# A change to a kernel

A Trainium2 kernel in raw Bass. Each change is traced through the code before it is run; then its result is given, and at the end why.

## The inputs

From the reference program:

~~~python
kernel_name = 'mk_cond_resid_d4_seqx_r4_4a1b00'
~~~

The reference program's inputs, by name, type and shape:

~~~text
x: float32 [64, 64, 1024]
itok_B_0_7: int32 [64]
itok_B_0_15: int32 [64]
itok_B_4_50: int32 [64]
itok_B_0_23: int32 [64]
L0_cond_W: float32 [1024, 1024]
L0_cond_Wr: float32 [8, 1024]
L0_cond_A: float32 [8, 16, 1024]
L0_cond_B: float32 [8, 1024, 16]
L1_cond_weights: float32 [16, 64, 64]
L2_cond_A: float32 [64, 1024, 16]
L2_cond_B: float32 [64, 16, 1024]
L3_cond_W: float32 [1024, 1024]
L3_cond_b: float32 [1024]
L3_cond_lora_As: float32 [32, 1024, 16]
L3_cond_lora_Bs: float32 [32, 16, 1024]
~~~

## The kernel

This version passes the check below. Parts that the changes do not touch are left out, as marked.

~~~python
import numpy as np
import concourse.bass as bass
from concourse import mybir
from contextlib import ExitStack
P = 128
TOKENS = 128
HALF = 512
STRASSEN = 416
S_ORDER = (0, 2, 1, 3)
def at(i, n):
    return i == n
def build(nc, x, stat, mov, a0, wr, wc, u3, u2k, d3k, bias3, lang_ids, ids, out):
    F32, F32R, I32, U32 = mybir.dt.float32, mybir.dt.float32r, mybir.dt.int32, mybir.dt.uint32
    ACT = mybir.ActivationFunctionType
    ALU = mybir.AluOpType
    TILES, _, KB, _ = x.shape
    D = KB * P
    EXPERTS = wr.shape[2]
    TB = wc.shape[1]
    BT = TOKENS // TB
    RANK = u2k.shape[3]
    BR = BT * RANK
    ER = EXPERTS * RANK
    HL = ER + EXPERTS
    MD = 2 * BR
# ... lines 26 to 28 left out
    hi, lo = 0, 1
    PASSES = ((hi, hi), (lo, hi), (hi, lo))
    M0_BLOCKS, B0_BLOCK, U2_BLOCKS = list(range(KB)), KB, list(range(KB + 1, 2 * KB + 1))
    D_CHUNKS, M3_CHUNKS = (0, 1, 2), (3, 4)
    TOGETHER, HALF_KB = 2, KB // 2
    M0_FIRST = M0_BLOCKS[HALF_KB:] + M0_BLOCKS[:HALF_KB]
    M0_BY_TWO = [s + h for s in range(HALF_KB) for h in (0, HALF_KB)]
    GROUPS = [(c, s) for c in D_CHUNKS for s in M0_FIRST + [B0_BLOCK]]
    GROUPS += [(3, s) for s in U2_BLOCKS + [B0_BLOCK] + M0_BLOCKS]
    GROUPS += [(4, s) for s in M0_BY_TWO + U2_BLOCKS + [B0_BLOCK]]
    G = len(GROUPS)
    FIRST = [min(g for g in range(G) if GROUPS[g][0] == c) for c in range(5)]
    LAST = [max(g for g in range(G) if GROUPS[g][0] == c) for c in range(5)]
    PER = HALF // RANK
    ROW = (KB + 1) * RANK
    RAW_AT, FULL = 2 * ROW, 2 * ROW + KB * RANK
    RING, BANKS = 4, 4
    STORES = 8
    SH = STRASSEN
    PL = D - 2 * SH
    PH = PL // 2
    SEGMENTS = {3: ((slice(0, PH), 0), (slice(PH, HALF), PL)), 4: ((slice(0, PH), PH), (slice(PH, HALF), PL + SH))}
    def stat_adds(g):
        return sum(GROUPS[n][1] in M0_BLOCKS for n in range(g + 1))
    def stats(g):
        return g - TOGETHER + 1
    def slot_loads(g):
        return g // RING + (1 if g % RING >= TOGETHER else 0)
    def halves(g, h):
        return h * TOGETHER + g + 1
    def piece(c, k):
        return c * KB + k
    def diagonal(c, k):
        parts = []
        for cols, first in SEGMENTS.get(c, ()):
            low, high = max(first, k * P), min(first + cols.stop - cols.start, (k + 1) * P)
            if low < high:
                parts.append((slice(cols.start + low - first, cols.start + high - first), slice(low - k * P, high - k * P)))
        return parts
    def mov_adds(c, k):
        return sum(len(diagonal(n // KB, n % KB)) for n in range(piece(c, k) + 1))
    def pieces_at(g):
        return [(c + 1, g - FIRST[c]) for c in range(4) if FIRST[c] <= g < FIRST[c] + KB]
    U3_FIRST, U3_UNITS = 1, 2 * NE3 * RANK // P
    OWN_FIRST, OWN = FIRST[3] + KB + 1, PER // 4
    def u3_at(g):
        return [g - U3_FIRST] if U3_FIRST <= g < U3_FIRST + U3_UNITS else []
    def tu_unit(g):
        c, s = GROUPS[g]
        return U3_UNITS + (c - M3_CHUNKS[0]) * KB + s - U2_BLOCKS[0]
    UNITS = U3_UNITS + 2 * KB
    def rows_stored(q):
        return sum(32 if n < U3_UNITS else 64 for n in range(q % 2, q + 1, 2))
    HL_AT = FIRST[3] + KB + 3
    M_DONE = FIRST[4] + len(M0_BLOCKS) - 1
    def combined(g):
        if FIRST[4] + 3 <= g <= FIRST[4] + KB + 1 and (g - FIRST[4]) % 2:
            return [(g - FIRST[4] - 3) // 2]
        return []
    MD_AT, P_AT, WCOLS = HL, HL + MD, HL + MD + PL
    YCOLS = MD + D
    YE = (0, MD + PL, MD + PL + SH, YCOLS)
    Y = [slice(a, b) for a, b in zip(YE, YE[1:])]
    OW = [b - a for a, b in zip(YE, YE[1:])]
    OK = [slice(MD if n == 0 else 0, OW[n]) for n in range(3)]
    OX = [slice(max(0, YE[n] - MD), YE[n + 1] - MD) for n in range(3)]
    YP, YL, YR = Y
    X0_AT, X1_AT, OWN_AT, S12_AT = [(G - 4 + n) % RING for n in range(4)]
    PAIRS = TILES // 2
    t2 = nc.dram_tensor("t2", (NE2, P, FULL), F32R, kind="Internal").ap()
    t3 = nc.dram_tensor("t3", (NE3, P, FULL), F32R, kind="Internal").ap()
    tu2 = nc.dram_tensor("tu2", (NE2, RANK, 2, D), F32R, kind="Internal").ap()
    tu3 = nc.dram_tensor("tu3", (NE3, RANK, 2, D), F32R, kind="Internal").ap()
    ctx = ExitStack()
    with ctx:
        def sb(name, shape, dt=F32):
            return ctx.enter_context(nc.sbuf_tensor(name, shape, dt))
        def pair(name, shape):
            return [sb(f"{name}_hi", shape, F32R), sb(f"{name}_lo", shape, F32R)]
        def raw_lo(name, shape):
            with nc.sbuf_tensor(f"{name}_raw", shape, F32) as raw:
                pass
            return raw, sb(f"{name}_lo", shape, F32R)
        def split_pair(name, shape):
            raw, lower = raw_lo(name, shape)
            return raw, [sb(f"{name}_hi", shape, F32R), lower]
        EVEN = 32
        sb("even_w", [P, EVEN])
        with ExitStack() as stages:
            md_a = stages.enter_context(nc.sbuf_tensor("md_a", [P, PER, 2 * ROW], F32R))
            md_b = stages.enter_context(nc.sbuf_tensor("md_b", [P, PER, 2 * ROW], F32R))
        mdst = [md_a, md_b, md_a]
        ROOM = (SH + 2 * EVEN - 1) // (2 * EVEN) * 2 * EVEN
        HALF_W = [P, HALF_KB, ROOM]
        kept_bytes = 2 * (KB * WCOLS + 3 * HALF_KB * ROOM) * 4
        gap_bytes = 8 * HALF_KB * ROOM * 4 - 2 * KB * HALF * 4
        assert (kept_bytes + gap_bytes) % (8 * EVEN) == 0
        assert 0 <= gap_bytes and 2 * PER * 2 * ROW * 4 <= kept_bytes + gap_bytes
        with ExitStack() as chunks:
            def chunk(name):
                with nc.sbuf_tensor(f"{name}_raw", [P, KB, HALF], F32) as raw:
                    pass
                lower = chunks.enter_context(nc.sbuf_tensor(f"{name}_lo", [P, KB, HALF], F32R))
                upper = chunks.enter_context(nc.sbuf_tensor(f"{name}_hi", [P, KB, HALF], F32R))
                return raw, [upper, lower]
            chunks.enter_context(nc.sbuf_tensor("before", [P, (kept_bytes + gap_bytes) // 4], F32))
            raw_b, chunk_b = chunk("chunk_b")
            raw_a, chunk_a = chunk("chunk_a")
        mraw, mchunk = [raw_a, raw_b], [chunk_a, chunk_b]
        w_raw, w = split_pair("w", [P, KB, WCOLS])
        def own(v):
            return v[:, :, 0:SH]
        def half_split(name):
            raw, both = split_pair(name, HALF_W)
            return own(raw), [own(v) for v in both]
        B11, B21, B22 = [[own(v) for v in pair(name, HALF_W)] for name in ("B11", "B21", "B22")]
        T1raw, T1 = half_split("T1")
        T2raw, T2 = half_split("T2")
        T3raw, T3 = half_split("T3")
        T4raw, T4 = half_split("T4")
        with ExitStack() as late:
            def late_sb(name, shape, dt=F32):
                return late.enter_context(nc.sbuf_tensor(name, shape, dt))
            yraw, y = [], []
            for n in range(2):
                with nc.sbuf_tensor(f"y{n}_raw", [P, YCOLS], F32) as raw:
                    pass
                yraw.append(raw)
                lower = late_sb(f"y{n}_lo", [P, YCOLS], F32R)
                y.append([late_sb(f"y{n}_hi", [P, YCOLS], F32R), lower])
            up2_wide = late_sb("up2", [P, BR + D], F32R)
            up3 = late_sb("up3", [P, D], F32R)
            outb = late_sb("outb", [P, D])
            part1 = late_sb("part1", [P, SH])
            part2 = late_sb("part2", [P, SH])
            late_bytes = (4 * YCOLS + BR + 3 * D + 2 * SH) * 4
        up2 = up2_wide[:, BR:BR + D]
        hole_a = sb("hole_a", [P, max(2 * KB * HALF, (late_bytes + 8 * EVEN - 1) // (8 * EVEN) * 2 * EVEN)])
        sraw, st = [], []
        for n in range(RING):
            if at(n, OWN_AT):
                with ExitStack() as own:
                    u2s = own.enter_context(nc.sbuf_tensor("u2s", [P, KB, 2, BT, RANK], F32R))
                    d3m = own.enter_context(nc.sbuf_tensor("d3m", [P, KB, 2, BT, RANK], F32R))
                    bias_row = own.enter_context(nc.sbuf_tensor("bias_row", [P, D], F32))
            raw, both = split_pair(f"stat{n}", [P, KB, P])
            sraw.append(raw)
            st.append(both)
        rraw, rst = [], []
        for n in range(2):
            raw, both = split_pair(f"rows{n}", [P, HALF])
            rraw.append(raw)
            rst.append(both)
        x0raw, x0, x1raw, x1 = sraw[X0_AT], st[X0_AT], sraw[X1_AT], st[X1_AT]
        upper, lower = slice(0, HALF_KB), slice(HALF_KB, KB)
        def blocks(rows):
            return rows[:, :].rearrange("p (k t) -> p k t", k=HALF_KB)
        Sraw = [sraw[S12_AT][:, upper, :], sraw[S12_AT][:, lower, :], blocks(rraw[0]), blocks(rraw[1])]
        S = [[st[S12_AT][n][:, upper, :] for n in (hi, lo)], [st[S12_AT][n][:, lower, :] for n in (hi, lo)],
             [blocks(rst[0][n]) for n in (hi, lo)], [blocks(rst[1][n]) for n in (hi, lo)]]
        A11, A12 = [v[:, upper, :] for v in x0], [v[:, lower, :] for v in x0]
        A22 = [v[:, lower, :] for v in x1]
        b03 = pair("b03", [P, YCOLS])
        mdraw = sb("mdraw", [P, 2 * BT, FULL], F32R)
        ident = sb("ident", [P, P])
        mixraw = sb("mixraw", [P, P])
        mixid, mix = zip(*[split_pair(f"mix{n}", [P, P]) for n in range(2)])
        IDS_ROWS = 32
        ids_sb = sb("ids_sb", [3 * IDS_ROWS, TILES * BT], I32)
        iota_e = sb("iota_e", [P, EXPERTS])
        rbias = sb("rbias", [P, TILES, EXPERTS])
        va = sb("va", [2 * BR, BR])
        vhi = sb("vhi", [BR, BR])
        vlo = sb("vlo", [BR, BR])
        vsum = [sb(f"vsum{n}", [BR, BR]) for n in range(2)]
        vrows = sb("vrows", [BR, BR, 2, 2], F32R)
        vturned = sb("vturned", [P, BR])
        udb = [sb(f"udb{n}", [P, BR], F32R) for n in range(3)]
        h2stack = sb("h2stack", [P, BT, RANK, 2, 2], F32R)
        h3stack = sb("h3stack", [P, BT, RANK, 2, 2], F32R)
        h2T = sb("h2T", [P, TOKENS], F32R)
        h3T = sb("h3T", [P, TOKENS], F32R)
        with ExitStack() as setup:
            lang_sb = setup.enter_context(nc.sbuf_tensor("lang_sb", [P, TILES * BT], I32))
            lang_f = setup.enter_context(nc.sbuf_tensor("lang_f", [P, TILES], F32))
        hg = sb("hg", [P, EXPERTS, RANK])
        hgT = [pair("hgTa", [P, TOKENS]), pair("hgTb", [P, TOKENS])]
        lg = sb("lg", [P, EXPERTS])
        top = sb("top", [P, 8])
        topi = sb("topi", [P, 8], U32)
        topf = sb("topf", [P, 2])
        gdiff = sb("gdiff", [P, 1])
        gexp = sb("gexp", [P, 1])
        gden = sb("gden", [P, 1])
        grec = sb("grec", [P, 1])
        gw = sb("gw", [P, 2])
        gsel = sb("gsel", [P, 2, EXPERTS])
        gates = sb("gates", [P, EXPERTS])
        def bank(name):
            return ctx.enter_context(nc.psum_tensor(name, [P, HALF], F32))
        ps_d = [bank(f"ps_d{n}") for n in range(3)]
        ps_w = bank("ps_w")
        ps_o = [bank(f"ps_o{n}") for n in range(3)]
        ps_s = bank("ps_s")
        ps_hgT, ps_h2T, ps_h3T = ps_s[:, 0:TOKENS], ps_s[:, TOKENS:2 * TOKENS], ps_s[:, 2 * TOKENS:3 * TOKENS]
        ps_ud = ps_s[0:2 * BR, 3 * TOKENS:3 * TOKENS + 2 * BR]
        ps_g = [*ps_o, ps_s]
        ps_x = ps_d[1]
        TURN_B, TURN_A = TILES - 2, TILES - 1
        up2_b, up3_b = [v[:, :, :].rearrange("p k t -> p (k t)")[:, 0:D] for v in (x0[hi], mdraw)]
        outb_b = x0raw[:, :, :].rearrange("p k t -> p (k t)")
        def plain_bank(t):
            return ps_d[0] if (t // 2 + t) % 2 == 0 else ps_d[2]
        def out_bank(turn, n):
            if at(turn, TURN_B):
                return (plain_bank(TILES - 1), plain_bank(TILES - 2), ps_x)[n]
            return ps_o[n]
        def sem(name):
            return ctx.enter_context(nc.semaphore(name))
# ... lines 248 to 271 left out
        dve_va, dve_vparts, dve_vsum, dve_vrows, dve_vturned, dve_udb = map(
            sem, ("dve_va", "dve_vparts", "dve_vsum", "dve_vrows", "dve_vturned", "dve_udb"))
# ... lines 274 to 285 left out
        CONSTS = 6
        SETS = BT + 2
        SQUARE = 32
        def pairs(step):
            step(0, False, False)
            step(1, True, False)
            for j in range(2, PAIRS - 1):
                step(j, True, True)
        def numbers(j):
            return 2 * j, 2 * j + 1, 2 * j - 2, 2 * j - 1, 2 * j - 3
        block = ctx.enter_context(nc.Block())
        @block.sync
        def _(sp):
            ids_at = ids_sb[:, :].rearrange("o (t b) -> o t b", b=BT)
            def load_stat(g):
                slot = g % RING
                if g >= RING:
                    sp.wait_ge(pe_group, g - RING + 1)
                sp.dma_start(sraw[slot][:, :, :], stat[GROUPS[g][1]]).then_inc(ld_stat[slot], 16)
            def load_piece(c, k):
                if c >= 2 and k == 0:
                    sp.wait_ge(pe_group, LAST[c - 2] + 1)
                sp.dma_start(mraw[c % 2][:, k, :], mov[c][:, k, :]).then_inc(ld_mov[c % 2][k], 16)
            def load_u3(u):
                if u >= 2:
                    sp.wait_ge(st_rows[u % 2], rows_stored(u - 2))
                rows, cols = u // 2 * P, u % 2 * HALF
                sp.dma_start(rraw[u % 2][:, :], u3[rows:rows + P, cols:cols + HALF]).then_inc(ld_u3[u % 2], 16)
            def store_rows(table, q, e, columns):
                n = P // RANK
                for part in (hi, lo):
                    for cols, first in columns:
                        rows = table[e * n:(e + 1) * n, :, part, first:first + cols.stop - cols.start].rearrange("a r c -> (a r) c")
                        sp.dma_start(rows.bitcast(F32), rst[q % 2][part][:, cols].bitcast(F32)).then_inc(st_rows[q % 2], 16)
            def store_u2(g):
                c, s = GROUPS[g]
                sp.wait_ge(dve_ev, g + 1)
                store_rows(tu2, tu_unit(g), s - U2_BLOCKS[0], SEGMENTS[c])
            def store_md(c, n):
                if n == 0:
                    sp.wait_ge(dve_ev, LAST[c] + 1)
                table, first = (t2, c * PER) if c < 2 else (t3, 0)
                own = slice(n * PER // STORES, (n + 1) * PER // STORES)
                sp.dma_start(table[first + own.start:first + own.stop, :, 0:RAW_AT].rearrange("a p f -> p a f").bitcast(F32),
                             mdst[c][:, own, :].bitcast(F32)).then_inc(st_md[c], 16)
            def store_own(n):
                first = n * OWN
                table, source, first = (t2, u2k, first) if first < NE2 else (t3, d3k, first - NE2)
                sp.dma_start(table[first:first + OWN, :, RAW_AT:FULL].bitcast(F32),
                             source[first:first + OWN].rearrange("a p k r -> a p (k r)")).then_inc(st_own, 16)
            def load_half(g, h):
                own = slice(h * HALF_KB, (h + 1) * HALF_KB)
                sp.dma_start(sraw[g][:, own, :], stat[GROUPS[g][1]][:, own, :]).then_inc(ld_half[g][h], 16)
            load_half(0, 0)
            load_piece(0, 0)
# ... lines 341 to 347 left out
            for g in range(TOGETHER, RING - 1):
                load_stat(g)
            sp.dma_start(lang_sb[:, :], lang_ids[None, :].to_broadcast([P, TILES * BT])).then_inc(ld_lang, 16)
            for which in range(3):
                own = ids[which * TILES * BT:(which + 1) * TILES * BT]
                sp.dma_start(ids_sb[which * IDS_ROWS:which * IDS_ROWS + 1, :], own[None, :]).then_inc(ld_ids, 16)
            load_piece(1, 0)
            def index(which, t, n):
                return [sp.value_load(ids_at[which * IDS_ROWS:which * IDS_ROWS + 1, t, b:b + 1], min_val=0, max_val=n - 1) for b in range(BT)]
            chosen2, chosen3 = {}, {}
            def choose(t):
                chosen2[t], chosen3[t] = index(AD2, t, NE2), index(AD3, t, NE3)
            def load_md(t):
                if not at(t, 0):
                    sp.wait_ge(pool_mb, t)
                    sp.wait_ge(pool_ud, 2 * t)
                for b in range(BT):
                    sp.dma_start(mdraw[:, b, :].bitcast(F32), t2[chosen2[t][b]].bitcast(F32)).then_inc(ld_md, 16)
                for b in range(BT):
                    sp.dma_start(mdraw[:, BT + b, :].bitcast(F32), t3[chosen3[t][b]].bitcast(F32)).then_inc(ld_md, 16)
            def load_mix(t, turn):
                chosen = index(COND, t, wc.shape[0])
                if not at(turn, 0):
                    sp.wait_ge(pool_mix, turn)
                for b in range(BT):
                    own = slice(b * TB, (b + 1) * TB)
                    sp.dma_start(mixraw[own, own], wc[chosen[b]]).then_inc(ld_mix, 16)
            def up_rows(chosen, table, up, arrived):
                for b in range(BT):
                    twice = table[chosen[b]].rearrange("r h c -> (r h) c")[:, None, :].to_broadcast([2 * RANK, 2, D])
                    sp.dma_start(up[b * 2 * BR:(b + 1) * 2 * BR, :].bitcast(F32), twice.bitcast(F32)).then_inc(arrived, 16)
            def load_up2(t):
                if not at(t, 0):
                    sp.wait_ge(pe_up2, t)
                up_rows(chosen2.pop(t), tu2, up2, ld_up2)
            def load_up3(t):
                if not at(t, 0):
                    sp.wait_ge(pe_out[2], t)
                up_rows(chosen3.pop(t), tu3, up3, ld_up3)
            def store_out(t):
                for n in range(3):
                    sp.wait_ge(dve_out[n], t + 1)
                sp.dma_start(out[t], outb[:, :]).then_inc(st_out, 16)
            def load_x0(j):
                if at(j, 0):
                    sp.wait_ge(pe_group, G - 3)
                else:
                    sp.wait_ge(pe_p[1], j)
                sp.dma_start(x0raw[:, :, :], x[2 * j]).then_inc(ld_x0, 16)
            def load_x1(j):
                if at(j, 0):
                    sp.wait_ge(pe_group, G - 2)
                else:
                    sp.wait_ge(pe_p[3], j)
                sp.dma_start(x1raw[:, :, :], x[2 * j + 1]).then_inc(ld_x1, 16)
            def load_s2(j):
                if at(j, 0):
                    sp.wait_ge(pe_group, G)
                else:
                    sp.wait_ge(pe_p[5], j)
                sp.dma_start(Sraw[1], x[2 * j][:, upper, :]).then_inc(ld_s[1], 16)
            def load_s3(j):
                if at(j, 0):
                    sp.wait_ge(st_rows[0], rows_stored(UNITS - 2))
                else:
                    sp.wait_ge(pe_p[6], j)
                sp.dma_start(Sraw[2], x[2 * j][:, upper, :]).then_inc(ld_s[2], 16)
            def load_s4(j):
                if at(j, 0):
                    sp.wait_ge(st_rows[1], rows_stored(UNITS - 1))
                else:
                    sp.wait_ge(pe_p[2], j)
                sp.dma_start(Sraw[3], x[2 * j][:, lower, :]).then_inc(ld_s[3], 16)
            for g in range(G):
# ... lines 422 to 448 left out
                if g == HL_AT - 2:
                    for made in D_CHUNKS:
                        sp.wait_ge(st_md[made], 16 * STORES)
                    sp.dma_start(w_raw[:, :, 0:ER], a0).then_inc(ld_hl, 16)
                    sp.dma_start(w_raw[:, :, ER:HL], wr).then_inc(ld_hl, 16)
            choose(1)
            load_s3(0)
# ... lines 456 to 461 left out
            sp.wait_ge(pe_group, G - 1)
            sp.dma_start(bias_row[:, :], bias3[None, :].to_broadcast([P, D])).then_inc(ld_bias, 16)
            def step(j, back, fin):
                a, b, a1, b1, b2 = numbers(j)
# ... lines 466 to 520 left out
        def _(pool):
# ... lines 522 to 531 left out
            def stat_identity(g):
                s = GROUPS[g][1]
                if s in M0_BLOCKS:
                    raw = sraw[g % RING]
                    if g < TOGETHER:
                        pool.wait_ge(ld_half[g][s // HALF_KB], 16)
                    else:
                        pool.wait_ge(ld_stat[g % RING], 16 * slot_loads(g))
                    nc.gpsimd.tensor_tensor(out=raw[:, s, :], in0=raw[:, s, :], in1=ident[:, :], op=ALU.add).then_inc(pool_stat, 1)
            def mov_identity(c, k):
                for cols, ones in diagonal(c, k):
                    own = mraw[c % 2][:, k, cols]
                    pool.wait_ge(ld_mov[c % 2][k], 16 * (c // 2 + 1))
                    nc.gpsimd.tensor_tensor(out=own, in0=own, in1=ident[:, ones], op=ALU.add).then_inc(pool_mov, 1)
            for g in range(3):
                stat_identity(g)
# ... lines 548 to 552 left out
            def place_w(t):
                pool.wait_ge(ld_md, 16 * 2 * BT * (t + 1))
                if at(t, 0):
                    for made in D_CHUNKS:
                        pool.wait_ge(st_md[made], 16 * STORES)
                else:
                    pool.wait_ge(pe_hl, t)
                for part in (hi, lo):
                    rows = mdraw[:, :, part * ROW:part * ROW + KB * RANK]
                    last = nc.gpsimd.tensor_copy(w[part][:, :, MD_AT:P_AT].rearrange("p k (q r) -> p k q r", r=RANK),
                                                 rows.rearrange("p q (k r) -> p k q r", r=RANK))
                last.then_inc(pool_md, 1)
            def place_b(t):
                if not at(t, 0):
                    pool.wait_ge(pe_xp, t)
                for part in (hi, lo):
                    rows = mdraw[:, :, part * ROW + KB * RANK:(part + 1) * ROW]
                    last = nc.gpsimd.tensor_copy(b03[part][:, 0:MD].rearrange("p (q r) -> p q r", r=RANK), rows)
                last.then_inc(pool_mb, 1)
            def ud_lo(t):
                for n, (first, dst) in enumerate(((0, u2s), (BT, d3m))):
                    raw = mdraw[:, first:first + BT, RAW_AT:FULL].bitcast(F32).rearrange("p b (k r) -> p b k r", r=RANK)
                    pool.wait_ge(act_ud, 2 * t + n + 1)
                    nc.gpsimd.tensor_tensor(out=dst[:, :, lo, :, :].rearrange("p k b r -> p b k r"), in0=raw,
                                            in1=dst[:, :, hi, :, :].rearrange("p k b r -> p b k r").bitcast(F32),
                                            op=ALU.subtract).then_inc(pool_ud, 1)
            def mix_identity(t):
                pool.wait_ge(ld_mix, 16 * BT * (t + 1))
                if t > 1:
                    pool.wait_ge(pe_mix, t - 1)
                nc.gpsimd.tensor_tensor(out=mixid[t % 2][:, :], in0=mixraw[:, :], in1=ident[:, :], op=ALU.add).then_inc(pool_mix, 1)
            def place_udb(t):
                if not at(t, 0):
                    pool.wait_ge(pe_up2, t)
                pool.wait_ge(dve_udb, t + 1)
                nc.gpsimd.tensor_copy(up2_wide[:, 0:BR], udb[t % 3][:, :]).then_inc(pool_udb, 1)
            def sums(j):
                def combine(dst, in0, in1, op):
                    nc.gpsimd.tensor_tensor(out=dst, in0=in0, in1=in1, op=op).then_inc(pool_s, 1)
# ... lines 592 to 623 left out
            def last(j):
                a, b, a1, b1, b2 = numbers(j)
                place_udb(a1)
                sums(j)
                place_w(b)
                ud_lo(b)
                mix_identity(b1)
                place_udb(b1)
                mix_identity(TURN_B)
                place_b(b)
                mix_identity(TURN_A)
# ... lines 635 to 637 left out
        def _(act):
            def round_to(dst, src):
                return nc.scalar.activation(dst, src, ACT.Copy)
            def stat_hi(g):
                if GROUPS[g][1] in M0_BLOCKS:
                    act.wait_ge(pool_stat, stat_adds(g))
                else:
                    act.wait_ge(ld_stat[g % RING], 16 * slot_loads(g))
                round_to(st[g % RING][hi][:, :, :], sraw[g % RING][:, :, :]).then_inc(act_stat, 1)
            def piece_hi(c, k):
                if diagonal(c, k):
                    act.wait_ge(pool_mov, mov_adds(c, k))
                else:
                    act.wait_ge(ld_mov[c % 2][k], 16 * (c // 2 + 1))
                round_to(mchunk[c % 2][hi][:, k, :], mraw[c % 2][:, k, :]).then_inc(act_mov, 1)
            def u3_hi(u):
                act.wait_ge(ld_u3[u % 2], 16 * (u // 2 + 1))
                round_to(rst[u % 2][hi][:, :], rraw[u % 2][:, :]).then_inc(act_u3, 1)
            def group_hi(g):
# ... lines 657 to 672 left out
                else:
# ... lines 674 to 680 left out
                    else:
                        block = T3raw[:, s, :] if s < HALF_KB else B22[hi][:, s - HALF_KB, :]
                    round_to(block, src[:, cols]).then_inc(act_ev, 1)
            def t_hi(n):
                act.wait_ge(dve_t4, n + 1)
                for raw, both in ((T1raw, T1), (T2raw, T2), (T3raw, T3), (T4raw, T4)):
                    last = round_to(both[hi][:, n, :], raw[:, n, :])
                last.then_inc(act_t, 1)
            def half_hi(g, h):
                own = slice(h * HALF_KB, (h + 1) * HALF_KB)
                if h == GROUPS[g][1] // HALF_KB:
                    act.wait_ge(pool_stat, stat_adds(g))
                else:
                    act.wait_ge(ld_half[g][h], 16)
                round_to(st[g][hi][:, own, :], sraw[g][:, own, :]).then_inc(act_half, 1)
            half_hi(0, 0)
            piece_hi(0, 0)
# ... lines 698 to 704 left out
            def x0_hi(j):
                act.wait_ge(ld_x0, 16 * (j + 1))
                round_to(x0[hi][:, :, :], x0raw[:, :, :]).then_inc(act_x0, 1)
            for g in range(G):
# ... lines 709 to 718 left out
                if g == HL_AT:
                    act.wait_ge(ld_hl, 32)
                    round_to(w[hi][:, :, 0:HL], w_raw[:, :, 0:HL]).then_inc(act_hl, 1)
            def x1_hi(j):
                act.wait_ge(ld_x1, 16 * (j + 1))
                round_to(x1[hi][:, :, :], x1raw[:, :, :]).then_inc(act_x1, 1)
            def s_hi(j):
                for n, which in enumerate(S_ORDER):
                    act.wait_ge(pool_s, 4 * j + n + 1)
                    round_to(S[which][hi], Sraw[which]).then_inc(act_s, 1)
            def ud_hi(t):
                act.wait_ge(ld_md, 16 * 2 * BT * (t + 1))
                if not at(t, 0):
                    act.wait_ge(pe_ud, t)
                for first, dst in ((0, u2s), (BT, d3m)):
                    raw = mdraw[:, first:first + BT, RAW_AT:FULL].bitcast(F32).rearrange("p b (k r) -> p b k r", r=RANK)
                    round_to(dst[:, :, hi, :, :].rearrange("p k b r -> p b k r"), raw).then_inc(act_ud, 1)
            def mix_hi(t):
                act.wait_ge(pool_mix, t + 1)
                round_to(mix[t % 2][hi][:, :], mixid[t % 2][:, :]).then_inc(act_mix, 1)
            def gate_exp(t):
                act.wait_ge(dve_diff, t + 1)
                nc.scalar.activation(gexp[:, :], gdiff[:, :], ACT.Exp).then_inc(act_exp, 1)
            def hidden(t, rows, cols):
                return out_bank(t, 0)[rows, cols][:, :, None].to_broadcast([TB, RANK, 2])
            def h2_hi(t):
                act.wait_ge(pe_h, t + 1)
                for b in range(BT):
                    rows = slice(b * TB, (b + 1) * TB)
                    last = round_to(h2stack[rows, b, :, :, 0], hidden(t, rows, slice(b * RANK, (b + 1) * RANK)))
                last.then_inc(act_h2, 1)
            def h3_hi(t):
                act.wait_ge(pe_h3, t + 1)
                for b in range(BT):
                    rows = slice(b * TB, (b + 1) * TB)
                    last = nc.scalar.activation(h3stack[rows, b, :, :, 0], hidden(t, rows, slice(BR + b * RANK, BR + (b + 1) * RANK)),
                                                ACT.Copy, scale=SCALE3)
                last.then_inc(act_h3, 1)
            def h2T_copy(t):
                act.wait_ge(pe_h2T, t + 1)
                round_to(h2T[:, :], ps_h2T).then_inc(act_h2T, 1)
            def h3T_copy(t, squares=0):
                act.wait_ge(pe_h3T, t + 1)
                if squares:
                    act.wait_ge(pe_ud, squares)
                round_to(h3T[:, :], ps_h3T).then_inc(act_h3T, 1)
            def hgT_hi(t, squares=0):
                act.wait_ge(pe_hgT, t + 1)
                if squares:
                    act.wait_ge(pe_ud, squares)
                round_to(hgT[t % 2][hi][:, :], ps_hgT).then_inc(act_hgT, 1)
            def plain_hi(t):
                act.wait_ge(pe_xp, t + 1)
                round_to(y[t % 2][hi][:, YP], plain_bank(t)[:, HL:WCOLS]).then_inc(act_yp, 1)
            x0_hi(0)
            act.wait_ge(pe_group, G - 1)
# ... lines 775 to 777 left out
            def Ra_hi(j):
                act.wait_ge(dve_Ra_raw, j + 1)
                round_to(y[0][hi][:, YR], yraw[0][:, YR]).then_inc(act_Ra, 1)
            def La_hi(j):
                act.wait_ge(dve_La_raw, j + 1)
                round_to(y[0][hi][:, YL], yraw[0][:, YL]).then_inc(act_La, 1)
            def Rb_hi(j):
                act.wait_ge(dve_Rb_raw, j + 1)
                round_to(y[1][hi][:, YR], yraw[1][:, YR]).then_inc(act_Rb, 1)
            def Lb_hi(j):
                act.wait_ge(pe_Lb, j + 1)
                round_to(y[1][hi][:, YL], ps_w[:, 0:SH]).then_inc(act_Lb, 1)
            def after_P1(j):
                act.wait_ge(pe_p[0], j + 1)
                if not at(j, 0):
                    act.wait_ge(dve_Rb_part, j)
                round_to(part1[:, :], ps_w[:, 0:SH]).then_inc(act_part, 1)
            def after_P6(j):
                act.wait_ge(pe_p[5], j + 1)
                if not at(j, 0):
                    act.wait_ge(dve_Ra_raw, j)
                round_to(part2[:, :], ps_w[:, 0:SH]).then_inc(act_part, 1)
            def after_P7(j):
                act.wait_ge(dve_La_raw, j + 1)
                act.wait_ge(pe_p[6], j + 1)
                round_to(part1[:, :], ps_w[:, 0:SH]).then_inc(act_part, 1)
            def fore(j, back, fin):
                a, b, a1, b1, b2 = numbers(j)
# ... lines 806 to 875 left out
        def _(dve):
            def rest(dst, src, rounded):
                return nc.vector.tensor_tensor(out=dst, in0=src, in1=rounded.bitcast(F32), op=ALU.subtract)
            def stat_lo(g):
                dve.wait_ge(act_stat, stats(g))
                rest(st[g % RING][lo][:, :, :], sraw[g % RING][:, :, :], st[g % RING][hi][:, :, :]).then_inc(dve_stat, 1)
            def piece_lo(c, k):
                dve.wait_ge(act_mov, piece(c, k) + 1)
                rest(mchunk[c % 2][lo][:, k, :], mraw[c % 2][:, k, :], mchunk[c % 2][hi][:, k, :]).then_inc(dve_mov, 1)
            def u3_lo(u):
                dve.wait_ge(act_u3, u + 1)
                rest(rst[u % 2][lo][:, :], rraw[u % 2][:, :], rst[u % 2][hi][:, :]).then_inc(dve_u3, 1)
            def group_lo(g):
# ... lines 889 to 902 left out
                else:
# ... lines 904 to 906 left out
                    if c == 3:
                        both = B11 if s < HALF_KB else B21
                        rest(both[lo][:, n, :], src[:, cols], both[hi][:, n, :]).then_inc(dve_ev, 1)
                    elif s < HALF_KB:
                        last.then_inc(dve_ev, 1)
# ... lines 912 to 926 left out
            def t_lo(n):
                dve.wait_ge(act_t, n + 1)
                for raw, both in ((T1raw, T1), (T2raw, T2), (T3raw, T3), (T4raw, T4)):
                    last = rest(both[lo][:, n, :], raw[:, n, :], both[hi][:, n, :])
                last.then_inc(dve_t, 1)
            def half_lo(g, h):
                own = slice(h * HALF_KB, (h + 1) * HALF_KB)
                dve.wait_ge(act_half, halves(g, h))
                rest(st[g][lo][:, own, :], sraw[g][:, own, :], st[g][hi][:, own, :]).then_inc(dve_half, 1)
            half_lo(0, 0)
            piece_lo(0, 0)
# ... lines 938 to 947 left out
            for b in range(BT):
                rows = slice(b * TB, (b + 1) * TB)
                nc.vector.tensor_copy(lang_f[rows, :], lang_at[rows, b, :]).then_inc(dve_set, 1)
            dve.wait_ge(dve_set, BT)
            nc.vector.tensor_tensor(out=rbias[:, :, :], in0=lang_f[:, :, None].to_broadcast([P, TILES, EXPERTS]),
                                    in1=iota_e[:, None, :].to_broadcast([P, TILES, EXPERTS]), op=ALU.is_equal).then_inc(dve_set, 1)
            dve.wait_ge(dve_set, BT + 1)
            nc.vector.tensor_scalar(rbias[:, :, :], rbias[:, :, :], LANG_BIAS, None, ALU.mult).then_inc(dve_set, 1)
            dve.wait_ge(dve_set, SETS)
            def x0_lo(j):
                dve.wait_ge(act_x0, j + 1)
                rest(x0[lo][:, :, :], x0raw[:, :, :], x0[hi][:, :, :]).then_inc(dve_x0, 1)
            for g in range(G):
# ... lines 961 to 972 left out
                if g == HL_AT:
                    dve.wait_ge(act_hl, 1)
                    rest(w[lo][:, :, 0:HL], w_raw[:, :, 0:HL], w[hi][:, :, 0:HL]).then_inc(dve_hl, 1)
            def gate(t):
                dve.wait_ge(pe_hl, t + 1)
# ... lines 978 to 986 left out
                dve.wait_ge(act_exp, t + 1)
                nc.vector.tensor_scalar(gden[:, :], gexp[:, :], 1.0, None, ALU.add).then_inc(dve_gden, 1)
                dve.wait_ge(dve_gden, t + 1)
                nc.vector.reciprocal(grec[:, :], gden[:, :]).then_inc(dve_grec, 1)
                dve.wait_ge(dve_grec, t + 1)
                nc.vector.tensor_scalar(gw[:, 0:1], grec[:, :], SCALE0, None, ALU.mult).then_inc(dve_gw0, 1)
                dve.wait_ge(dve_gw0, t + 1)
                nc.vector.tensor_scalar(gw[:, 1:2], gexp[:, :], gw[:, 0:1], None, ALU.mult).then_inc(dve_gw1, 1)
                dve.wait_ge(dve_gw1, t + 1)
                for j in range(2):
# ... lines 997 to 1001 left out
                nc.vector.tensor_tensor(out=hg[:, :, :], in0=plain_bank(t)[:, 0:ER].rearrange("p (e r) -> p e r", r=RANK),
                                        in1=gates[:, :, None].to_broadcast([P, EXPERTS, RANK]), op=ALU.mult).then_inc(dve_hg, 1)
            def x1_lo(j):
                dve.wait_ge(act_x1, j + 1)
                dve.wait_ge(pool_s, 4 * j + 2)
                rest(x1[lo][:, :, :], x1raw[:, :, :], x1[hi][:, :, :]).then_inc(dve_x1, 1)
            def s_lo(j, n):
                which = S_ORDER[n]
                dve.wait_ge(act_s, 4 * j + n + 1)
                if which == 0:
                    dve.wait_ge(pool_s, 4 * j + 3)
                elif which == 1:
                    dve.wait_ge(pool_s, 4 * j + 4)
                rest(S[which][lo], Sraw[which], S[which][hi]).then_inc(dve_s, 1)
            def mix_lo(t):
                dve.wait_ge(act_mix, t + 1)
                rest(mix[t % 2][lo][:, :], mixid[t % 2][:, :], mix[t % 2][hi][:, :]).then_inc(dve_mix, 1)
            def stack_lo(t, rows, b, cols, stacked, scale):
                src = out_bank(t, 0)[rows, cols][:, :, None].to_broadcast([TB, RANK, 2])
                return nc.vector.scalar_tensor_tensor(out=stacked[rows, b, :, :, 1], in0=src, scalar=scale,
                                                      in1=stacked[rows, b, :, :, 0].bitcast(F32), op0=ALU.mult,
                                                      op1=ALU.subtract)
            def h2_lo(t):
                dve.wait_ge(act_h2, t + 1)
                for b in range(BT):
                    last = stack_lo(t, slice(b * TB, (b + 1) * TB), b, slice(b * RANK, (b + 1) * RANK), h2stack, 1.0)
                last.then_inc(dve_h2, 1)
            def h3_lo(t):
                dve.wait_ge(act_h3, t + 1)
                for b in range(BT):
                    last = stack_lo(t, slice(b * TB, (b + 1) * TB), b, slice(BR + b * RANK, BR + (b + 1) * RANK), h3stack, SCALE3)
                last.then_inc(dve_h3, 1)
            def hidden_sum(t):
                dve.wait_ge(pe_ud, t + 1)
                nc.vector.tensor_copy(va[:, :], ps_ud[:, 0:BR]).then_inc(dve_va, 1)
                dve.wait_ge(dve_va, t + 1)
                for n, dst in enumerate((vhi, vlo)):
                    rows = slice(n * BR, (n + 1) * BR)
                    nc.vector.tensor_tensor(out=dst[:, :], in0=ps_ud[rows, BR:2 * BR], in1=va[rows, :], op=ALU.add).then_inc(dve_vparts, 1)
                dve.wait_ge(dve_vparts, 2 * t + 2)
                nc.vector.tensor_tensor(out=vsum[t % 2][:, :], in0=vhi[:, :], in1=vlo[:, :], op=ALU.add).then_inc(dve_vsum, 1)
            def hidden_rows(t):
                both = vsum[t % 2][:, :, None].to_broadcast([BR, BR, 2])
                dve.wait_ge(dve_vsum, t + 1)
                nc.vector.tensor_copy(vrows[:, :, hi, :], both).then_inc(dve_vrows, 1)
                dve.wait_ge(dve_vrows, 2 * t + 1)
                nc.vector.tensor_tensor(out=vrows[:, :, lo, :], in0=both, in1=vrows[:, :, hi, :].bitcast(F32),
                                        op=ALU.subtract).then_inc(dve_vrows, 1)
                dve.wait_ge(dve_vrows, 2 * t + 2)
                flat = vrows[:, :, :, :].rearrange("p r h e -> p (r h e)").bitcast(F32)
                for first in range(0, P, SQUARE):
                    last = nc.vector.transpose(vturned[first:first + SQUARE, :], flat[:, first:first + SQUARE])
                last.then_inc(dve_vturned, 1)
                dve.wait_ge(dve_vturned, t + 1)
                nc.vector.tensor_copy(udb[t % 3][:, :], vturned[:, :]).then_inc(dve_udb, 1)
            def hgT_lo(t):
                dve.wait_ge(act_hgT, t + 1)
                rest(hgT[t % 2][lo][:, :], ps_hgT, hgT[t % 2][hi][:, :]).then_inc(dve_hgT, 1)
            def plain_lo(t):
                dve.wait_ge(act_yp, t + 1)
                rest(y[t % 2][lo][:, YP], plain_bank(t)[:, HL:WCOLS], y[t % 2][hi][:, YP]).then_inc(dve_yp, 1)
            def bias_piece(turn, n, dst):
                dve.wait_ge(pe_out[n], turn + 1)
                nc.vector.tensor_tensor(out=dst[:, OX[n]], in0=out_bank(turn, n)[:, OK[n]], in1=bias_row[:, OX[n]],
                                        op=ALU.add).then_inc(dve_out[n], 1)
            def add_bias(t):
                if at(t, 0):
                    dve.wait_ge(ld_bias, 16)
                else:
                    dve.wait_ge(st_out, 16 * t)
                for n in range(3):
                    bias_piece(t, n, outb)
            def Ra_raw(j):
                dve.wait_ge(pe_Ra, j + 1)
                nc.vector.tensor_tensor(out=yraw[0][:, YR], in0=plain_bank(2 * j)[:, 0:SH], in1=part2[:, :],
                                        op=ALU.add).then_inc(dve_Ra_raw, 1)
            def Ra_lo(j):
                dve.wait_ge(act_Ra, j + 1)
                rest(y[0][lo][:, YR], yraw[0][:, YR], y[0][hi][:, YR]).then_inc(dve_Ra, 1)
            def Lb_lo(j):
                dve.wait_ge(act_Lb, j + 1)
                rest(y[1][lo][:, YL], ps_w[:, 0:SH], y[1][hi][:, YL]).then_inc(dve_Lb, 1)
            def La_raw(j):
                dve.wait_ge(pe_La, j + 1)
                dve.wait_ge(act_part, 3 * j + 1)
                nc.vector.tensor_tensor(out=yraw[0][:, YL], in0=ps_x[:, 0:SH], in1=part1[:, :],
                                        op=ALU.add).then_inc(dve_La_raw, 1)
            def La_lo(j):
                dve.wait_ge(act_La, j + 1)
                rest(y[0][lo][:, YL], yraw[0][:, YL], y[0][hi][:, YL]).then_inc(dve_La, 1)
            def Rb_raw(j):
                dve.wait_ge(pe_p[4], j + 1)
                dve.wait_ge(act_part, 3 * j + 3)
                if not at(j, 0):
                    dve.wait_ge(pe_mix, 2 * j)
                nc.vector.tensor_tensor(out=yraw[1][:, YR], in0=plain_bank(2 * j)[:, 0:SH], in1=part1[:, :],
                                        op=ALU.add).then_inc(dve_Rb_part, 1)
                dve.wait_ge(pe_Rb, j + 1)
                dve.wait_ge(dve_Rb_part, j + 1)
                nc.vector.tensor_tensor(out=yraw[1][:, YR], in0=ps_x[:, 0:SH], in1=yraw[1][:, YR],
                                        op=ALU.add).then_inc(dve_Rb_raw, 1)
            def Rb_lo(j):
                dve.wait_ge(act_Rb, j + 1)
                rest(y[1][lo][:, YR], yraw[1][:, YR], y[1][hi][:, YR]).then_inc(dve_Rb, 1)
# ... lines 1106 to 1187 left out
        def _(pe):
            WARM_UP = 14
# ... lines 1190 to 1192 left out
            def product(g, k):
                c = GROUPS[g][0]
                for m, (a, v) in enumerate(PASSES):
                    last = nc.tensor.matmul(ps_g[g % BANKS][:, :], st[g % RING][a][:, k, :], mchunk[c % 2][v][:, k, :],
                                            start=k == 0 and m == 0, stop=k == KB - 1 and m == len(PASSES) - 1)
                return last
# ... lines 1199 to 1215 left out
            def plain(t, ks):
                rows = x0 if t % 2 == 0 else x1
                for k in ks:
                    for m, (a, c) in enumerate(PASSES):
                        last = nc.tensor.matmul(plain_bank(t)[:, 0:WCOLS], rows[a][:, k, :], w[c][:, k, :],
                                                start=k == 0 and m == 0, stop=k == KB - 1 and m == len(PASSES) - 1,
                                                skip_group_check=True)
                return last
            def winograd(ps, rows, weights, first, ks=range(HALF_KB)):
                for k in ks:
                    for m, (a, c) in enumerate(PASSES):
                        last = nc.tensor.matmul(ps[:, 0:SH], rows[a][:, k, :], weights[c][:, k, :],
                                                start=first and k == 0 and m == 0, stop=k == HALF_KB - 1 and m == len(PASSES) - 1,
                                                skip_group_check=True)
                return last
            def experts(t, ps, cols, first=False):
                for m, (a, c) in enumerate(PASSES):
                    last = nc.tensor.matmul(ps, hgT[t % 2][a][:, :], b03[c][:, cols], start=first and m == 0,
                                            stop=m == len(PASSES) - 1, skip_group_check=True)
                return last
            def mixed_piece(turn, t, n, first=True):
                for m, (a, c) in enumerate(PASSES):
                    last = nc.tensor.matmul(out_bank(turn, n)[:, 0:OW[n]], mix[turn % 2][a][:, :], y[t % 2][c][:, Y[n]],
                                            start=first and m == 0, stop=m == len(PASSES) - 1, skip_group_check=True)
                return last
            def mixed(t):
                mixed_piece(t, t, 0).then_inc(pe_h, 1)
                for n in (1, 2):
                    last = mixed_piece(t, t, n)
                last.then_inc(pe_mix, 1)
            def ranks(stackT, up, turn, n, first=False):
                return nc.tensor.matmul(out_bank(turn, n)[:, OK[n]], stackT[:, :], up[:, OX[n]], start=first, stop=True,
                                        skip_group_check=True)
            def hidden_product(t):
                pe.wait_ge(pool_ud, 2 * t + 2)
                for k in range(KB):
                    last = nc.tensor.matmul(ps_ud, d3m[:, k, :, :, :].rearrange("p h b r -> p (h b r)"),
                                            u2s[:, k, :, :, :].rearrange("p h b r -> p (h b r)"), start=k == 0, stop=k == KB - 1)
                last.then_inc(pe_ud, 1)
            def gated_rows(t):
                pe.wait_ge(dve_hg, t + 1)
                nc.tensor.transpose(ps_hgT, hg[:, :, :].rearrange("p e r -> p (e r)"), ident[:, :]).then_inc(pe_hgT, 1)
            def h2_rows(t):
                pe.wait_ge(dve_h2, t + 1)
                nc.tensor.transpose(ps_h2T, h2stack[:, :, :, :, :].rearrange("p b r h e -> p (b r h e)").bitcast(F32),
                                    ident[:, :]).then_inc(pe_h2T, 1)
            def h3_rows(t):
                pe.wait_ge(dve_h3, t + 1)
                nc.tensor.transpose(ps_h3T, h3stack[:, :, :, :, :].rearrange("p b r h e -> p (b r h e)").bitcast(F32),
                                    ident[:, :]).then_inc(pe_h3T, 1)
            def hidden_ranks(turn, t):
                pe.wait_ge(dve_udb, t + 1)
                nc.tensor.matmul(out_bank(turn, 0)[:, BR:2 * BR], h2T[:, :], udb[t % 3][:, :], start=False, stop=True,
                                 skip_group_check=True).then_inc(pe_h3, 1)
            def ranks2(t):
                pe.wait_ge(act_h2T, t + 1)
                pe.wait_ge(ld_up2, 16 * BT * (t + 1))
                pe.wait_ge(pool_udb, t + 1)
                nc.tensor.matmul(ps_o[0][:, BR:OW[0]], h2T[:, :], up2_wide[:, 0:OW[0] - BR], start=False, stop=True,
                                 skip_group_check=True).then_inc(pe_h3, 1)
                for n in (1, 2):
                    last = ranks(h2T, up2, t, n)
                last.then_inc(pe_up2, 1)
            def ranks3(t):
                pe.wait_ge(act_h3T, t + 1)
                pe.wait_ge(ld_up3, 16 * BT * (t + 1))
                for n in range(3):
                    ranks(h3T, up3, t, n).then_inc(pe_out[n], 1)
            def y_ready(t):
                pe.wait_ge(dve_mix, t + 1)
                pe.wait_ge(dve_yp, t + 1)
                pe.wait_ge(dve_La if at(t % 2, 0) else dve_Lb, t // 2 + 1)
                pe.wait_ge(dve_Ra if at(t % 2, 0) else dve_Rb, t // 2 + 1)
            def fore(j, back, fin):
# ... lines 1290 to 1345 left out
                pe.wait_ge(pool_mb, a + 1)
                experts(a, plain_bank(a)[:, HL:WCOLS], YP).then_inc(pe_xp, 1)
                experts(a, ps_x[:, 0:SH], YL).then_inc(pe_La, 1)
            def step(j, back, fin):
                a, b, a1, b1, b2 = numbers(j)
# ... lines 1351 to 1368 left out
                pe.wait_ge(pool_mb, b + 1)
                experts(b, plain_bank(b)[:, HL:WCOLS], YP).then_inc(pe_xp, 1)
                pe.wait_ge(dve_La_raw, j + 1)
                experts(b, ps_x[:, 0:SH], YR, True).then_inc(pe_Rb, 1)
                pe.wait_ge(act_part, 3 * j + 3)
                winograd(ps_w, A22, T4, False).then_inc(pe_p[3], 1)
                experts(b, ps_w[:, 0:SH], YL).then_inc(pe_Lb, 1)
                if back:
                    h2_rows(b1)
                pe.wait_ge(dve_Rb_part, j + 1)
                pe.wait_ge(dve_s, 4 * j + 4)
                winograd(plain_bank(a), S[3], B22, False).then_inc(pe_p[2], 1)
                experts(a, plain_bank(a)[:, 0:SH], YR).then_inc(pe_Ra, 1)
                if back:
                    ranks2(b1)
            def last(j):
# ... lines 1385 to 1398 left out
                pe.wait_ge(pool_mb, b + 1)
                experts(b, plain_bank(b)[:, HL:WCOLS], YP).then_inc(pe_xp, 1)
                pe.wait_ge(dve_La_raw, j + 1)
                experts(b, ps_x[:, 0:SH], YR, True).then_inc(pe_Rb, 1)
                pe.wait_ge(dve_yp, a + 1)
                winograd(plain_bank(a), S[0], T1, True, front)
# ... lines 1405 to 1415 left out
                h2_rows(TURN_B)
                experts(a, plain_bank(a)[:, 0:SH], YR).then_inc(pe_Ra, 1)
                pe.wait_ge(dve_mix, TURN_A + 1)
                pe.wait_ge(dve_out[0], TURN_B)
# ... lines 1420 to 1462 left out
def kernel(x, itok_B_0_7, itok_B_0_15, itok_B_4_50, itok_B_0_23, L0_cond_W, L0_cond_Wr, L0_cond_A, L0_cond_B,
# ... lines 1464 to 1466 left out
    def a(v):
        return np.asarray(v)
    def contiguous(v):
        return np.ascontiguousarray(v)
    B, S, D = x.shape
    KB, TILES = D // P, B * S // TOKENS
    def by_block(m):
        m = a(m)
        m = m.reshape(m.shape[:-2] + (KB, P, m.shape[-1]))
        return contiguous(np.swapaxes(m, -3, -2))
    def cut(m, n):
        m = by_block(m)
        return contiguous(np.moveaxis(m.reshape(P, KB, -1, n), 2, 0))
    E, R, _ = L0_cond_A.shape
# ... lines 1481 to 1504 left out
    args = [nc.dram_tensor(n, v.shape, mybir.dt.from_np(v.dtype), kind="ExternalInput").ap() for n, v in arrays.items()]
    out = nc.dram_tensor("out", (TILES, TOKENS, D), mybir.dt.float32, kind="ExternalOutput").ap()
# ... lines 1507 to 1510 left out
~~~

## The check

Each version is built for the chip and then run in the instruction-level simulator with its race detector on. The run must end, and the outputs must be finite and agree with the reference within bounds. A version can fail by a data race, a semaphore race, a deadlock, NaN or inf, wrong values, a read of memory that it has not written, or a refusal by the build. The simulator fills memory that was never written with NaN and refuses most reads of bytes that still belong to an earlier tile.

## Change 1, to the kernel above

~~~diff
--- before.py
+++ after.py
@@ -120,7 +120,8 @@
         mdst = [md_a, md_b, md_a]
         ROOM = (SH + 2 * EVEN - 1) // (2 * EVEN) * 2 * EVEN
         HALF_W = [P, HALF_KB, ROOM]
-        kept_bytes = 2 * (KB * WCOLS + 3 * HALF_KB * ROOM) * 4
+        W_ROOM = (WCOLS + 2 * EVEN - 1) // (2 * EVEN) * 2 * EVEN
+        kept_bytes = 2 * (KB * W_ROOM + 3 * HALF_KB * ROOM) * 4
         gap_bytes = 8 * HALF_KB * ROOM * 4 - 2 * KB * HALF * 4
         assert (kept_bytes + gap_bytes) % (8 * EVEN) == 0
         assert 0 <= gap_bytes and 2 * PER * 2 * ROW * 4 <= kept_bytes + gap_bytes
@@ -135,12 +136,21 @@
             raw_b, chunk_b = chunk("chunk_b")
             raw_a, chunk_a = chunk("chunk_a")
         mraw, mchunk = [raw_a, raw_b], [chunk_a, chunk_b]
-        w_raw, w = split_pair("w", [P, KB, WCOLS])
-        def own(v):
-            return v[:, :, 0:SH]
+        def own(v, cols=SH):
+            return v[:, :, 0:cols]
+        w_raw, w = split_pair("w", [P, KB, W_ROOM])
+        w_raw, w = own(w_raw, WCOLS), [own(v, WCOLS) for v in w]
         def half_split(name):
             raw, both = split_pair(name, HALF_W)
             return own(raw), [own(v) for v in both]
+        SPARE = 13
+        with ExitStack() as spare:
+            spare_f32 = spare.enter_context(nc.sbuf_tensor("spare_f32", [P, SPARE, ROOM], F32))
+        with ExitStack() as spare:
+            spare_f32r = spare.enter_context(nc.sbuf_tensor("spare_f32r", [P, SPARE, ROOM], F32R))
+        assert ROOM - SH == BR
+        def small(n, rows):
+            return spare_f32[0:rows, n, SH:ROOM]
         B11, B21, B22 = [[own(v) for v in pair(name, HALF_W)] for name in ("B11", "B21", "B22")]
         T1raw, T1 = half_split("T1")
         T2raw, T2 = half_split("T2")
@@ -197,13 +207,10 @@
         ids_sb = sb("ids_sb", [3 * IDS_ROWS, TILES * BT], I32)
         iota_e = sb("iota_e", [P, EXPERTS])
         rbias = sb("rbias", [P, TILES, EXPERTS])
-        va = sb("va", [2 * BR, BR])
-        vhi = sb("vhi", [BR, BR])
-        vlo = sb("vlo", [BR, BR])
-        vsum = [sb(f"vsum{n}", [BR, BR]) for n in range(2)]
-        vrows = sb("vrows", [BR, BR, 2, 2], F32R)
-        vturned = sb("vturned", [P, BR])
-        udb = [sb(f"udb{n}", [P, BR], F32R) for n in range(3)]
+        va, vhi, vlo, vturned = small(0, 2 * BR), small(1, BR), small(2, BR), small(3, P)
+        vsum = [small(4 + n, BR) for n in range(2)]
+        udb = [spare_f32r[:, 6 + n, SH:ROOM] for n in range(3)]
+        vrows = spare_f32r[0:BR, 9:13, SH:ROOM]
         h2stack = sb("h2stack", [P, BT, RANK, 2, 2], F32R)
         h3stack = sb("h3stack", [P, BT, RANK, 2, 2], F32R)
         h2T = sb("h2T", [P, TOKENS], F32R)
@@ -1041,16 +1048,17 @@
                 dve.wait_ge(dve_vparts, 2 * t + 2)
                 nc.vector.tensor_tensor(out=vsum[t % 2][:, :], in0=vhi[:, :], in1=vlo[:, :], op=ALU.add).then_inc(dve_vsum, 1)
             def hidden_rows(t):
-                both = vsum[t % 2][:, :, None].to_broadcast([BR, BR, 2])
+                squares = P // SQUARE
+                both = vsum[t % 2].rearrange("p (s r) -> p s r", s=squares)[:, :, :, None].to_broadcast([BR, squares, BR // squares, 2])
+                rows = vrows.rearrange("p s (r h e) -> p s r h e", h=2, e=2)
                 dve.wait_ge(dve_vsum, t + 1)
-                nc.vector.tensor_copy(vrows[:, :, hi, :], both).then_inc(dve_vrows, 1)
+                nc.vector.tensor_copy(rows[:, :, :, hi, :], both).then_inc(dve_vrows, 1)
                 dve.wait_ge(dve_vrows, 2 * t + 1)
-                nc.vector.tensor_tensor(out=vrows[:, :, lo, :], in0=both, in1=vrows[:, :, hi, :].bitcast(F32),
+                nc.vector.tensor_tensor(out=rows[:, :, :, lo, :], in0=both, in1=rows[:, :, :, hi, :].bitcast(F32),
                                         op=ALU.subtract).then_inc(dve_vrows, 1)
                 dve.wait_ge(dve_vrows, 2 * t + 2)
-                flat = vrows[:, :, :, :].rearrange("p r h e -> p (r h e)").bitcast(F32)
-                for first in range(0, P, SQUARE):
-                    last = nc.vector.transpose(vturned[first:first + SQUARE, :], flat[:, first:first + SQUARE])
+                for n in range(squares):
+                    last = nc.vector.transpose(vturned[n * SQUARE:(n + 1) * SQUARE, :], vrows[:, n, :].bitcast(F32))
                 last.then_inc(dve_vturned, 1)
                 dve.wait_ge(dve_vturned, t + 1)
                 nc.vector.tensor_copy(udb[t % 3][:, :], vturned[:, :]).then_inc(dve_udb, 1)
~~~

### Trace

1. Hunks in order.
 - `W_ROOM` enters `kept_bytes`, so the `before` placeholder grows and the chunk buffers move.
 - `own` gains `cols`. `w_raw` and `w` are allocated `W_ROOM` wide and viewed `WCOLS` wide.
 - `spare_f32` and `spare_f32r`, both `[P, 13, ROOM]`, are allocated and released one after the other, before `B11`. `small` cuts columns `SH:ROOM`.
 - `va, vhi, vlo, vturned, vsum, udb, vrows` become views of the spares, and their own tensors go.
 - `hidden_rows` gets a split of the 128 columns into 4 squares. No semaphore, wait or PSUM bank changes.

2. Sizes. `up[b * 2 * BR:(b + 1) * 2 * BR, :]` takes `2 * RANK` times 2 rows, so 2·BR = 4·RANK and BT = 2. `h2stack` flattens to BR·4 = 128 columns, so BR = 32, RANK = 16, TB = 64. `blocks` gives HALF_KB = 512/128 = 4, so KB = 8 and D = 1024. `hg` transposes into 128 rows, so ER = 128, EXPERTS = 8, HL = 136. MD = 64, PL = 1024 − 832 = 192, WCOLS = 392. ROOM = 479//64·64 = 448, W_ROOM = 455//64·64 = 448. `assert ROOM - SH == BR` gives 32 == 32 and holds.

3. Layout asserts. `kept_bytes` = 2·(3584 + 5376)·4 = 71680 (68096 before). `gap_bytes` = 57344 − 32768 = 24576. The sum 96256 is 376·256, so the modulus assert holds. Stages need 2·32·288·4 = 73728 ≤ 96256. Both asserts close.

4. Byte map, counted from the end of `even_w`: w lo 0–14336, w hi to 28672, B11 hi to 35840, B11 lo to 43008, B21 hi to 50176, B21 lo to 57344, B22 to 71680, T1 to 86016, T2 to 100352, T3 to 114688, T4 to 129024. Chunks: `before` to 96256, chunk_b to 129024, chunk_a to 161792. T4 still ends where chunk_a starts, so `late` and `hole_a` still lie on chunk_a. The T blocks keep their old offsets against chunk_b, because both moved by 3584. That half closes on equal shift.

5. Does the shift put B or T over a stage buffer it did not touch before? md_a is 0–36864 and md_b is 36864–73728. Old map: B11 hi in md_a, B11 lo 32256–39424 across both, B21 and B22 in md_b, T1 lo 68096–75264 over the end of md_b. New map: B11 hi in md_a, B11 lo 35840–43008 across both, B21 and B22 in md_b, T1 lo from 71680 over the end of md_b. w lies in md_a in both. The pairs of overlapping buffers are the same, so waits per stage buffer cover the same conflicts. The unseen waits of `group_hi` and `group_lo` are not relied on for any new pair.

6. Where do the spare rows lie? The spares start at 28672, each row 448·4 = 1792 bytes, 13 rows ending at 51968. Rows 0–3 are B11 hi, 4–7 B11 lo, 8–11 B21 hi, 12 the first row of B21 lo. Columns 416–447 of these rows are outside `own(v)`, which is `v[:, :, 0:SH]`. Each pair tensor is 4·448 words and starts at a multiple of 1792 from 28672, so no drift occurs. B data and small data share no byte.

7. Do the small views overlap each other? `va` 0, `vhi` 1, `vlo` 2, `vturned` 3, `vsum` 4 and 5, `udb` 6, 7, 8, `vrows` 9–12. All rows are distinct, and the F32 and F32R names never meet on one row. SPARE = 13 covers index 12.

8. The new sharing is in time, with md_a and md_b. Can `hidden_sum(0)` write `va` while a `store_md` DMA still reads those bytes? `hidden_sum(0)` waits for `pe_ud` ≥ 1. `hidden_product(0)` waits `pool_ud` ≥ 2, `ud_lo(0)` waits `act_ud`, and `ud_hi(0)` waits `ld_md` ≥ 64. That load reads t2 and t3, which the three `store_md` chunks write. The issue point of `load_md(0)` is left out. The printed `sp.wait_ge(st_md[made], 16 * STORES)` sits at `HL_AT - 2`, and `place_w(0)` carries the same wait on pool. Reading complete table rows requires all three stores, so the chain from stores to `va` exists as far as the printed table dependency shows. The Trainium skill (DMA: Bandwidth & Descriptors) says the full increment is what means the data has landed, and the waits use the full 16·8.

9. Index arithmetic of `hidden_rows`. `both` is vsum `[32, 32]` as `[32, 4, 8]` with a stride-0 pair, `[32, 4, 8, 2]`. `rows` splits 32 columns into r = 8, h = 2, e = 2. `rows[:, :, :, hi, :]` is `[32, 4, 8, 2]`, matching. Rank index q = 8s + r lands at square s, column 4r + 2h + e, that is 4q + 2h + e in total, the old flat order. For q = 0: square 0, column 0; q = 9: square 1, column 4, old 36 = 32 + 4; q = 31: square 3, column 28, old 124.

10. Operand legality. Free dims are s (step 448), r (step 4), e (step 1): three, which fits the three 3-D patterns the Trainium skill (DVE: scalar operands) gives for the tensor-tensor form. Partitions come from dim 0 only. Both inputs start at partition 0. Each transpose reads `vrows[:, n, :]`, 32×32, and writes partitions 0, 32, 64, 96 of `vturned`, as before. The transposes' starts are multiples of 128 bytes from a 4-byte-aligned base.

11. First reads. `vrows` hi and lo halves are written for every s, r, e before the transposes, behind `dve_vrows` ≥ 2t + 2. All four squares fill `vturned` before `dve_vturned`, then `udb` is written in full through its F32R name before `place_udb` and `hidden_ranks` read it. `va[rows, :]` with rows 32–63 lies inside the 64 rows written. No read covers a padding column that nobody wrote.

12. Reuse across trips. `udb[t % 3]`, `vsum[t % 2]` and their waits keep their index patterns: t = 0 uses rows 6 and 4, t = 4 uses 7 and 4. Rotation is unchanged.

13. w views. `w[c][:, k, :]` is 392 wide, and `plain_bank(t)[:, 0:WCOLS]` is 392. `w_raw[:, :, 0:ER]` and `MD_AT:P_AT` slice the view correctly. Later `with ExitStack() as own` rebinds `own`, but `half_split` and the B views have already run, so that closes.

14. Space. Growth is 3584 − 1664 = +1920 bytes. Large parts: 128 + 129024 + hole_a 33280 + stats 32768 + rows 8192 + b03 8704 + mdraw 6656 = 218752. ident, mixraw and mix add 3072; h stacks and transposes 2048; hg and hgT 2560; gate smalls about 230 to 400. That is about 226.8 thousand, plus about 36 to 40 bytes per tile and iota. With 16 tiles it is near 227.5 thousand against 229376 for 224 KiB. The old total was already above 208 KiB, so the full 16 KiB scratch is not reserved here. TILES is not worked out here. This stays the residual risk.

15. Weighing. No race, index or initialisation fault was found. The riskiest new access is the `va` to `vrows` group over md_a and md_b bytes, closed by the `st_md` waits ahead of the table loads and the `ld_md` to `pe_ud` chain; interleaving with B11/B21 closes on `v[:, :, 0:cols]`. The remaining doubt is the space margin. The forecast is that the version passes.

Verdict before the run: it passes the check (chance of passing: 86 in 100).

### Result

The version passed the check. It also gave the right result on a Trainium2 chip.

## Why change 1 passed

A near version read memory that it had not written, or went out of bounds:

~~~text
RuntimeError: Attempt to read data for sbuf tensor spare_f32 (id: 19) accessed memory that's potentially conflicting with
  - spare_f32r (line 150, 
~~~

From that version to this one:

~~~diff
--- before.py
+++ after.py
@@ -211,5 +211,5 @@
         vsum = [small(4 + n, BR) for n in range(2)]
         udb = [spare_f32r[:, 6 + n, SH:ROOM] for n in range(3)]
-        vrows = [v[0:BR, 9:13, SH:ROOM] for v in (spare_f32, spare_f32r)]
+        vrows = spare_f32r[0:BR, 9:13, SH:ROOM]
         h2stack = sb("h2stack", [P, BT, RANK, 2, 2], F32R)
         h3stack = sb("h3stack", [P, BT, RANK, 2, 2], F32R)
@@ -1051,13 +1051,13 @@
                 squares = P // SQUARE
                 both = vsum[t % 2].rearrange("p (s r) -> p s r", s=squares)[:, :, :, None].to_broadcast([BR, squares, BR // squares, 2])
-                raw, rows = [v.rearrange("p s (r h e) -> p s r h e", h=2, e=2) for v in vrows]
+                rows = vrows.rearrange("p s (r h e) -> p s r h e", h=2, e=2)
                 dve.wait_ge(dve_vsum, t + 1)
                 nc.vector.tensor_copy(rows[:, :, :, hi, :], both).then_inc(dve_vrows, 1)
                 dve.wait_ge(dve_vrows, 2 * t + 1)
-                nc.vector.tensor_tensor(out=rows[:, :, :, lo, :], in0=both, in1=raw[:, :, :, hi, :],
+                nc.vector.tensor_tensor(out=rows[:, :, :, lo, :], in0=both, in1=rows[:, :, :, hi, :].bitcast(F32),
                                         op=ALU.subtract).then_inc(dve_vrows, 1)
                 dve.wait_ge(dve_vrows, 2 * t + 2)
                 for n in range(squares):
-                    last = nc.vector.transpose(vturned[n * SQUARE:(n + 1) * SQUARE, :], vrows[0][:, n, :])
+                    last = nc.vector.transpose(vturned[n * SQUARE:(n + 1) * SQUARE, :], vrows[:, n, :].bitcast(F32))
                 last.then_inc(dve_vturned, 1)
                 dve.wait_ge(dve_vturned, t + 1)
~~~

The easiest place to break was the new sharing of bytes under two names. `spare_f32` and `spare_f32r` occupy the same range, and both also cover `B11`, `B21` hi and the first row of `B21` lo. Two things keep this right. The small tensors take only columns `SH:ROOM` (416 to 447), while the block data stays in `v[:, :, 0:cols]`. Each spare row is also used under one name only: rows 0 to 5 as `spare_f32`, rows 6 to 12 as `spare_f32r`. `vrows = spare_f32r[0:BR, 9:13, SH:ROOM]` is written and read through that name, with `.bitcast(F32)` on the reads.

The near version wrote rows 9 to 12 through `spare_f32r`. It then read them through `spare_f32`, as `in1=raw[:, :, :, hi, :]` and as `vrows[0][:, n, :]` in the transpose. Its message refuses a read of `spare_f32` as conflicting with `spare_f32r`. The first such read is likely the one in the subtract, since the message names no instruction. The rule comes from the message and the check's text: in most reads, bytes must be read under the tensor that last wrote them; that a bitcast view keeps that tensor is shown by the passing version's `.bitcast(F32)` reads. The addresses are the same in both versions, so harm on a chip from the near version is unlikely (not run).

The trace in hindsight. The forecast was right. Step 7 decided it ("the F32 and F32R names never meet on one row"), together with step 6 on disjoint columns and step 11 on reads through the F32R name. Recounted: 71680 + 24576 = 96256; 28672 + 13·1792 = 51968; 3584 − 1664 = 1920; the large parts sum to 218752. Step 8 rested partly on the left-out issue point of `load_md(0)`, and step 5 on left-out waits in `group_hi` and `group_lo`. Step 14 lacked the value of TILES. The pass settles the space doubt and, for the checker, the order after the stage stores. The chip run gave the right result but does not by itself prove that order.

To carry over. When small tensors move into the padding of other tensors through overlapping placeholders of two dtypes, check that their bytes miss the host's data columns and that each row is written and read under one placeholder's name, with the dtype changed by a bitcast of that same view.
